# A change to a kernel

A Trainium2 kernel in raw Bass. Each change is traced through the code before it is run; then its result is given, and at the end why.

## The inputs

From the reference program:

~~~python
kernel_name = 'mk_seq_postln_d1_jaxref_r4_5f6fe2'
~~~

The reference program's inputs, by name, type and shape:

~~~text
L0_attn_x: float32 [2, 2048, 256]
L0_attn_Wq: float32 [256, 1024]
L0_attn_Wk: float32 [256, 1024]
L0_attn_Wv: float32 [256, 1024]
L0_attn_Wproj: float32 [1024, 256]
L0_attn_q_rms_w: float32 [64]
L0_attn_k_rms_w: float32 [64]
L0_attn_omega: float32 [16]
L0_attn_u: float32 [16, 64]
L0_ffn_w1_w: float32 [1024, 256]
L0_ffn_w1_s: float32 [1024]
L0_ffn_w2_w: float32 [1024, 256]
L0_ffn_w2_s: float32 [1024]
L0_ffn_h1_w: float32 [1024, 1024]
L0_ffn_h1_s: float32 [1024]
L0_ffn_h2_w: float32 [1024, 1024]
L0_ffn_h2_s: float32 [1024]
L0_ffn_w3_w: float32 [256, 1024]
L0_ffn_w3_s: float32 [256]
~~~

## The kernel

This version passes the check below. Parts that the changes do not touch are left out, as marked.

~~~python
import concourse.bass as bass
from concourse import mybir
from contextlib import ExitStack
F32 = mybir.dt.float32
F32R = mybir.dt.float32r
ACT = mybir.ActivationFunctionType
ALU = mybir.AluOpType
AX = mybir.AxisListType
B, T, C = 2, 2048, 256
H, D = 16, 64
HID = 1024
P = 128
TT = T // P
KC = C // P
QB = 512
NQB = T // QB
TQ = QB // P
NEG = -1.0e30
EPS_RMS, EPS_U, EPS_LN = 1e-5, 1e-6, 1e-5
CQ, CK, CG, CV = 0, D, 2 * D, 2 * D + 1
WCOLS = 3 * D + 2
ONE = WCOLS - 1
R_BIAS, R_SHIFT = D, 96
UNITS = [(qb, kt) for qb in range(NQB) for kt in range(TQ * (qb + 1))]
MAXES = [(qt, kc) for qt in range(TT) for kc in range(qt // TQ + 1)]
NU, NM = len(UNITS), len(MAXES)
LAG = 2
PR = 4
NPJ = TT // 2
# ... lines 30 to 76 stand in the diff
    with ctx:
        def sb(name, shape, dt=F32):
            return ctx.enter_context(nc.sbuf_tensor(name, shape, dt))
        def pb(name):
            return ctx.enter_context(nc.psum_tensor(name, [P, 512], F32))
        def sem(name):
            return ctx.enter_context(nc.semaphore(name))
        ident = sb("ident", [P, P])
# ... lines 85 to 88 left out
        acc = sb("acc", [P, TT, C])
        xt_hi = sb("xt_hi", [P, KC, T], F32R)
        xt_lo = sb("xt_lo", [P, KC, T], F32R)
        w_in = sb("w_in", [P, KC, WCOLS])
# ... lines 93 to 99 stand in the diff
        q_twice = [sb(f"q_twice{i}", [P, T], F32R) for i in range(2)]
        k_ext = [sb(f"k_ext{i}", [P, T], F32R) for i in range(2)]
        q_ext = [sb(f"q_ext{i}", [P, T], F32R) for i in range(2)]
        q_max = [sb(f"q_max{i}", [P, T], F32R) for i in range(2)]
        bias = [sb(f"bias{i}", [P, TT, NQB]) for i in range(2)]
        away = sb("away", [P, TT, NQB])
# ... lines 106 to 110 left out
        wp_in = sb("wp_in", [P, C])
        wp_hi = sb("wp_hi", [P, C], F32R)
        wp_lo = sb("wp_lo", [P, C], F32R)
        sumsq = sb("sumsq", [P, 2, TT])
        mean_sq = sb("mean_sq", [P, 2, TT])
        rs = sb("rs", [P, 2, TT])
        power = sb("power", [P, 2 * TT])
# ... lines 118 to 122 left out
        recip = sb("recip", [P, TQ])
# ... lines 124 to 126 left out
        omega_eff = sb("omega_eff", [P, H])
        slopes = sb("slopes", [P, H])
        u_gate = sb("u_gate", [P, H, D])
        u_norm = sb("u_norm", [P, 2, H])
        half = sb("half", [P, H])
        one = sb("one", [P, KC])
# ... lines 133 to 139 left out
        ps_y = pb("ps_y")
        s_par = sem("s_par")
        s_cg = sem("s_cg")
        s_cv = sem("s_cv")
        s_ce = sem("s_ce")
# ... lines 145 to 151 stand in the diff
        wp_load = sem("wp_load")
        wp_done = sem("wp_done")
        pj_full = sem("pj_full")
        pj_free = sem("pj_free")
        sq_done = sem("sq_done")
        ss_part = sem("ss_part")
        ms_done = sem("ms_done")
        rs_done = sem("rs_done")
        nrm = sem("nrm")
        gate = sem("gate")
        gate_e = sem("gate_e")
        tok_done = sem("tok_done")
# ... lines 164 to 170 stand in the diff
        st_full = sem("st_full")
        ex_done = sem("ex_done")
        pv_done = sem("pv_done")
        rc_done = sem("rc_done")
        y_done = sem("y_done")
        ym_full = sem("ym_full")
        ym_free = sem("ym_free")
        yt_done = sem("yt_done")
        bn_done = sem("bn_done")
        lnv_done = sem("lnv_done")
# ... lines 181 to 199 stand in the diff
            for w, src in ((rms_in[:, 0, :], q_rms_w), (rms_in[:, 1, :], k_rms_w), (omega_eff[:], omega),
                           (u_gate[:].rearrange("p h d -> p (h d)"), u.rearrange("h d -> (h d)"))):
                sp.dma_start(w, src.partition_broadcast(P)).then_inc(s_par, 16)
            def load_weights(n, h):
                sp.wait_ge(w_done, 1 + 2 * n)
# ... lines 205 to 236 stand in the diff
            def link(ins):
                made[0] += 1
                ins.then_inc(s_cg, 1)
                gp.wait_ge(s_cg, made[0])
            link(nc.gpsimd.memset(ident[:], 0.0))
            link(nc.gpsimd.memset(mask_f[:], 0.0))
            link(nc.gpsimd.memset(k_tok[:], 0.0))
            link(nc.gpsimd.memset(q_tok[:], 0.0))
            link(nc.gpsimd.memset(y_tok[:], 0.0))
            link(nc.gpsimd.memset(power[:], -0.5))
# ... lines 247 to 253 stand in the diff
                link(nc.gpsimd.memset(slopes[:, h:h + 1], 2.0 ** (-0.5 * (h + 1))))
            link(nc.gpsimd.affine_select(out=ident[:], in_=ident[:], compare_op=ALU.not_equal, fill=1.0, base=0,
                                        pattern=[[-1, P]], channel_multiplier=1))
            link(nc.gpsimd.affine_select(out=mask_f[:, 0, :], in_=mask_f[:, 0, :], compare_op=ALU.is_ge, fill=NEG,
# ... lines 258 to 271 left out
                               allow_small_or_imprecise_dtypes=True))
            assert made[0] == GP_CONSTANTS
            gp.wait_ge(s_cv, 2)
# ... lines 275 to 336 stand in the diff
                        off = max(0, kt - TQ * qb) * P
# ... lines 338 to 369 stand in the diff
                e, s, z, p, r = (g[:, i, :] for i in (1, 2, 3, 4, 5))
                link(nc.vector.tensor_scalar(s, e, 2.0, None, ALU.add))
                link(nc.vector.reciprocal(r, s))
# ... lines 373 to 381 left out
            def link(ins):
                count[0] += 1
                ins.then_inc(s_cv, 1)
                dve.wait_ge(s_cv, count[0])
# ... lines 386 to 409 left out
            dve.sem_inc(wg_done, 1)
            dve.sem_inc(ms_done, 1)
            dve.sem_inc(gate, 1)
            dve.sem_inc(tr_free, 1)
            dve.sem_inc(mx_free, 2)
            dve.sem_inc(nm_done, 1)
            dve.sem_inc(y_done, 1)
# ... lines 417 to 474 stand in the diff
                        cols = slice((i // 2) * QB, (i // 2 + 1) * QB)
                        dve.wait_ge(qk_hi, 1 + 2 * NQB * m + i + 1)
                        dst, hi = ((k_split[s][D:P, cols], k_ext[s]), (q_ext[s][0:D, cols], q_max[s]))[i % 2]
                        nc.vector.tensor_tensor(dst, ps_t[0:D, :], hi[0:D, cols].bitcast(F32), ALU.subtract).then_inc(tr_free, 1)
                    if step[0] == "max":
                        v = step[1]
                        qt, kc = MAXES[v]
                        width = min(QB, (qt + 1) * P - kc * QB)
                        dve.wait_ge(mx_full, NM * m + v + 1)
                        if v == 0:
                            dve.wait_ge(nm_done, 1 + NQB * m)
                        nc.vector.tensor_reduce(maxes[:, qt, kc:kc + 1], ps_m[v % 2][:, 0:width], AX.X, ALU.max).then_inc(mx_free, 1)
                    if step[0] == "negmax":
                        qb = step[1]
                        dve.wait_ge(mx_free, 2 + NM * m + group_end(qb))
                        nc.vector.tensor_reduce(neg_max[:, qb * TQ:(qb + 1) * TQ], maxes[:, qb * TQ:(qb + 1) * TQ, 0:qb + 1],
                                                AX.X, ALU.max, negate=True).then_inc(nm_done, 1)
                    if step[0] == "shift":
                        qb = step[1]
                        dve.wait_ge(tr_full, 1 + NTR * m + 2 * NQB + qb + 1)
                        nc.vector.tensor_copy(q_ext[s][R_SHIFT:R_SHIFT + 1, qb * QB:(qb + 1) * QB],
                                              ps_t[R_SHIFT:R_SHIFT + 1, :]).then_inc(tr_free, 1)
                    if step[0] == "divide":
                        qb = step[1]
                        pv = ps_v[:, 0:TQ * (D + 1)].rearrange("p (t c) -> p t c", t=TQ)
                        dve.wait_ge(pv_done, BEFORE + NU * n + len([1 for q, _ in UNITS if q <= qb]))
                        dve.wait_ge(y_done, 1 + NQB * n + qb)
                        nc.vector.reciprocal(recip[:], pv[:, :, D]).then_inc(rc_done, 1)
                        dve.wait_ge(rc_done, NQB * n + qb + 1)
                        nc.vector.tensor_tensor(y_tok[:, qb * TQ:(qb + 1) * TQ, second * D:(second + 1) * D],
                                                pv[:, :, 0:D], recip[:].unsqueeze(2).broadcast_to([P, TQ, D]), ALU.mult).then_inc(y_done, 1)
# ... lines 506 to 537 stand in the diff
            pe.sem_inc(pj_full, 1)
# ... lines 539 to 563 stand in the diff
                        diag = kt >= TQ * qb
# ... lines 565 to 571 stand in the diff
                        k = slice(kt * P, (kt + 1) * P)
                        nc.tensor.matmul(out, k_split[second][:, k], q_twice[second][:, q], start=True, stop=False)
                        last = nc.tensor.matmul(out, k_ext[second][:, k], q_ext[second][:, q], start=False, stop=not diag)
# ... lines 575 to 577 left out
                    if step[0] == "values":
                        u_ = step[1]
                        qb, kt = UNITS[u_]
                        pe.wait_ge(ex_done, BEFORE + NU * n + u_ + 1)
                        if kt == 0:
                            pe.wait_ge(y_done, 1 + NQB * n + qb)
# ... lines 584 to 599 stand in the diff
                                                 [((xt_hi[:, k, tok], xt_lo[:, k, tok]), (w_hi[:, k, :], w_lo[:, k, :]))
                                                  for k in range(KC)])
                        last.then_inc(pj_full, 1)
                    if step[0] == "turn":
                        i = step[1]
                        if i == 0:
                            pe.wait_ge(gate, 1 + GATE * (m + 1))
                        pe.wait_ge(tr_free, 1 + NTR * m + i)
# ... lines 608 to 611 left out
                    if step[0] == "max":
                        v = step[1]
                        qt, kc = MAXES[v]
                        if kc == 0 and qt % TQ == 0:
                            pe.wait_ge(qk_hi, 1 + 2 * NQB * m + 2 * (qt // TQ) + 2)
                        pe.wait_ge(mx_free, 2 + NM * m + v + 1 - 2)
# ... lines 618 to 624 left out
                    if step[0] == "shift":
                        qb = step[1]
                        pe.wait_ge(nm_done, 1 + NQB * m + qb + 1)
                        pe.wait_ge(tr_free, 1 + NTR * m + 2 * NQB + qb)
                        for t in range(TQ):
                            col = neg_max[:, qb * TQ + t:qb * TQ + t + 1]
                            last = nc.tensor.matmul(ps_t[:, t * P:(t + 1) * P], col.broadcast_to([P, P]), ident_r[:],
                                                    start=True, stop=True)
# ... lines 633 to 651 stand in the diff
NT = NTOK // P
STAGES = 4
AR = 4
# ... lines 655 to 657 left out
        last = nc.tensor.matmul(out, a, c, start=i == 0, stop=i == len(terms) - 1)
    return last
def stage_target(item, half, table):
    hi, lo, row, narrow = table[item]
# ... lines 662 to 665 left out
def ffn_up(nc, x1_dram, w1_w, w1_s, w2_w, w2_s, h1_w, h1_s, a_dram):
    ctx = ExitStack()
    with ctx:
        def sb(name, shape, dt=F32):
            return ctx.enter_context(nc.sbuf_tensor(name, shape, dt))
        def pb(name):
            return ctx.enter_context(nc.psum_tensor(name, [P, 512], F32))
        def sem(name):
            return ctx.enter_context(nc.semaphore(name))
        ident = sb("up_ident", [P, P])
# ... lines 676 to 698 left out
        xt_hi = sem("up_xt_hi")
# ... lines 700 to 730 left out
        def _(sp):
# ... lines 732 to 744 left out
        def _(gp):
# ... lines 746 to 750 left out
        def _(act):
# ... lines 752 to 760 left out
            def turn_x(i):
                for e in range(2):
                    act.wait_ge(xt_full, 2 * i + e + 1)
                    nc.scalar.activation(x_hi[:, :, 2 * e * P:2 * (e + 1) * P],
                                         ps_t[e][:].rearrange("p (k t) -> p k t", k=KC), ACT.Copy).then_inc(xt_hi, 1)
# ... lines 766 to 781 left out
        def _(dve):
# ... lines 783 to 792 left out
            def turn_x(i):
                for e in range(2):
                    dve.wait_ge(xt_hi, 2 * i + e + 1)
                    cut = slice(2 * e * P, 2 * (e + 1) * P)
                    nc.vector.tensor_tensor(x_lo[:, :, cut], ps_t[e][:].rearrange("p (k t) -> p k t", k=KC),
                                            x_hi[:, :, cut].bitcast(F32), ALU.subtract).then_inc(xt_free, 1)
# ... lines 799 to 810 left out
        def _(pe):
# ... lines 812 to 821 left out
            def turn_x(i):
                pe.wait_ge(x_load, 16 * (i + 1))
                for e in range(2):
                    pe.wait_ge(xt_free, 2 * i + e + 1)
                    for k in range(KC):
                        for t in range(2):
                            last = nc.tensor.transpose(ps_t[e][:, (2 * k + t) * P:(2 * k + t + 1) * P],
                                                       x_tok[:, 2 * e + t, k * P:(k + 1) * P], ident[:])
                    last.then_inc(xt_full, 1)
# ... lines 831 to 852 left out
def ffn_down(nc, a_dram, x1_dram, h2_w, h2_s, w3_w, w3_s, out):
    ctx = ExitStack()
    with ctx:
        def sb(name, shape, dt=F32):
            return ctx.enter_context(nc.sbuf_tensor(name, shape, dt))
        def pb(name):
            return ctx.enter_context(nc.psum_tensor(name, [P, 512], F32))
        def sem(name):
            return ctx.enter_context(nc.semaphore(name))
        ident = sb("dn_ident", [P, P])
# ... lines 863 to 875 left out
        rs = sb("dn_rs", [P, 2, NT])
        power = sb("dn_power", [P, NT])
# ... lines 878 to 897 left out
        bn_done = sem("dn_bn_done")
        var_done = sem("dn_var_done")
        rs_done = sem("dn_rs_done")
        ln_done = sem("dn_ln_done")
# ... lines 902 to 1083 left out
~~~

## The check

Each version is built for the chip and then run in the instruction-level simulator with its race detector on. The run must end, and the outputs must be finite and agree with the reference within bounds. A version can fail by a data race, a semaphore race, a deadlock, NaN or inf, wrong values, a read of memory that it has not written, or a refusal by the build. The simulator fills memory that was never written with NaN and refuses most reads of bytes that still belong to an earlier tile.

## Change 1, to the kernel above

~~~diff
--- before.py
+++ after.py
@@ -30,47 +30,57 @@
 NTR = 2 * NQB + NQB
 NYM = 3
 NXT = TT // 2
-YMB = NXT + (H // 2) * NQB * NYM
-GATE = 24
+PAIRS = H // 2
+OUTS = NQB * NYM
+GATE = 23
+GP_CONSTANTS = 20 + H + 2
 BEFORE = 2 * NU
-GP_CONSTANTS = 22 + H
 def group_end(qb):
     return sum(1 for qt, _ in MAXES if qt // TQ <= qb)
-def segment_steps(main, prep, second):
-    steps = []
-    prep_at = {}
-    if prep:
-        for j in range(NPJ):
-            prep_at.setdefault(j, []).append(("project", j))
-        prep_at.setdefault(8, []).append(("square",))
-        prep_at.setdefault(11, []).append(("sumsq",))
-        prep_at.setdefault(17, []).append(("normalise",))
-        for i in range(2 * NQB):
-            prep_at.setdefault(19 + i, []).append(("turn", i))
-        v = 0
-        first, last = 22, NU - 1
-        for qb in range(NQB):
-            n = group_end(qb) - v
-            for w in range(n):
-                at = first + (v + w) * (last - first) // (NM - 1)
-                at = max(at, 19 + 2 * qb + 2)
-                prep_at.setdefault(at, []).append(("max", v + w))
-            v += n
-            prep_at.setdefault(at, []).append(("negmax", qb))
-            prep_at.setdefault(min(max(at + 1, 19 + 2 * NQB), NU + 1), []).append(("shift", qb))
-    for u in range(NU + LAG + 1):
-        if main and u < NU:
+def segment_steps(main, turned, projected, more, odd, new_x):
+    extra = []
+    if turned:
+        extra += [(0.0, ("values in",)), (0.0, ("bias",))]
+        extra += [(0.01 + 0.03 * i, ("turn", i)) for i in range(2 * NQB)]
+        last_turn = 0.01 + 0.03 * (2 * NQB - 1)
+        for v, (qt, kc) in enumerate(MAXES):
+            qb = qt // TQ
+            at = max(0.10 + 0.84 * v / (NM - 1), 0.01 + 0.03 * (2 * qb + 1) + 0.02)
+            extra.append((at, ("max", v)))
+            if v + 1 == group_end(qb):
+                extra.append((at, ("negmax", qb)))
+                extra.append((max(at + 0.02, last_turn + 0.02 + 0.001 * qb), ("shift", qb)))
+    if new_x:
+        extra += [(0.005 + 0.028 * j, ("new x", j)) for j in range(NXT)]
+    if projected:
+        extra += [(0.26 + 0.025 * j, ("project", j)) for j in range(NPJ)]
+        extra += [(0.47, ("square",)), (0.56, ("sumsq",)), (0.57, ("power",)), (0.72, ("gate a",)), (0.75, ("gate exp",)),
+                  (0.79, ("gate b",)), (0.86, ("gate c",))]
+    if more:
+        extra += [(0.60, ("weights",))]
+    if main and not odd:
+        extra += [(0.12, ("output weights",))]
+    extra.sort(key=lambda e: e[0])
+    if not main:
+        return [step for _, step in extra]
+    length = [min(TQ, TQ * (qb + 1) - kt) for qb, kt in UNITS]
+    total = sum(length)
+    steps, done, outs = [], 0, []
+    for u in range(NU + LAG):
+        if u < NU:
             steps.append(("scores", u))
-        if main and LAG <= u < NU + LAG:
+            done += length[u]
+        if u >= LAG:
             steps.append(("values", u - LAG))
             qb, kt = UNITS[u - LAG]
             if kt == TQ * (qb + 1) - 1:
                 steps.append(("divide", qb))
-                if second:
-                    for i in range(NYM):
-                        prep_at.setdefault(min(u + 1 + i, NU + LAG), []).append(("out", qb, i))
-        if main or prep:
-            steps.extend(prep_at.get(u, []))
+                if odd:
+                    outs += [(u + 1 + 2 * i, ("out", qb, i)) for i in range(NYM)]
+        while outs and (outs[0][0] <= u or u == NU + LAG - 1):
+            steps.append(outs.pop(0)[1])
+        while extra and (extra[0][0] * total <= done or u == NU + LAG - 1):
+            steps.append(extra.pop(0)[1])
     return steps
 def attention(nc, x, wq, wk, wv, wproj, q_rms_w, k_rms_w, omega, u, x1_dram):
     ctx = ExitStack()
@@ -93,7 +103,9 @@
         w_hi = sb("w_hi", [P, KC, WCOLS], F32R)
         w_lo = sb("w_lo", [P, KC, WCOLS], F32R)
         wg_tmp = sb("wg_tmp", [P, KC, D])
-        raw = [sb(f"raw{i}", [P, TT, WCOLS]) for i in range(2)]
+        raw = sb("raw", [P, TT, WCOLS])
+        values = [sb(f"values{i}", [P, TT, D + 1]) for i in range(2)]
+        x_rows = [sb(f"x_rows{i}", [P, 2, C]) for i in range(2)]
         k_tok = sb("k_tok", [P, TT, P])
         q_tok = sb("q_tok", [P, TT, P])
         k_split = [sb(f"k_split{i}", [P, T], F32R) for i in range(2)]
@@ -145,7 +157,10 @@
         s_pw = sem("s_pw")
         s_const = sem("s_const")
         x_in = sem("x_in")
+        xr_in = [sem(f"xr_in{i}") for i in range(2)]
         w_load = sem("w_load")
+        v_in = sem("v_in")
+        bias_done = sem("bias_done")
         wg_t = sem("wg_t")
         wg_done = sem("wg_done")
         w_done = sem("w_done")
@@ -164,7 +179,7 @@
         tr_full = sem("tr_full")
         tr_free = sem("tr_free")
         qk_hi = sem("qk_hi")
-        dup = [sem(f"dup{i}") for i in range(NQB)]
+        dup = [[sem(f"dup{i}{qb}") for qb in range(NQB)] for i in range(2)]
         mx_full = sem("mx_full")
         mx_free = sem("mx_free")
         nm_done = sem("nm_done")
@@ -181,19 +196,42 @@
         lnr_done = sem("lnr_done")
         ln_done = sem("ln_done")
         x1_out = sem("x1_out")
-        def over_heads(eng, segment, begin, end):
-            with eng.Fori(0, B) as b:
-                begin(b)
-                segment(b, None, 0, 0, 0)
-                with eng.Fori(0, H // 2 - 1) as hp:
-                    segment(b, 2 * hp, 2 * hp + 1, 0, hp)
-                    segment(b, 2 * hp + 1, 2 * hp + 2, 1, hp)
-                hp = H // 2 - 1
-                segment(b, 2 * hp, 2 * hp + 1, 0, hp)
-                segment(b, 2 * hp + 1, None, 1, hp)
-                end(b)
-        def steps_of(main, prep, second):
-            return segment_steps(main is not None, prep is not None, second == 1)
+        class Segment:
+            def __init__(self, main, turned, projected, h_projected, w, h_w, slot, pair=0, hp=0, ym=0, yt=0, ym_last=0, new_x=False):
+                self.main, self.turned, self.projected, self.h_projected = main, turned, projected, h_projected
+                self.w, self.h_w, self.slot, self.other = w, h_w, slot, 1 - slot
+                self.pair, self.hp, self.ym, self.yt, self.ym_last, self.new_x = pair, hp, ym, yt, ym_last, new_x
+                self.steps = segment_steps(main is not None, turned is not None, projected is not None,
+                                           w is not None, slot == 1, new_x)
+        def over_heads(eng, begin, segment, end):
+            begin()
+            segment(Segment(None, None, 0, 0, 1, 1, 1))
+            segment(Segment(None, 0, 1, 1, 2, 2, 1))
+            def pair_of(first, hp, batch):
+                g = 2 * (first + hp)
+                ym = NXT * (batch + 1) + OUTS * (first + hp)
+                yt = NXT * (batch + 1) + NQB * (first + hp)
+                h = 2 * hp
+                segment(Segment(g, g + 1, g + 2, h + 2, g + 3, h + 3, 0, first + hp, hp, ym, yt, ym))
+                return g, h, ym, yt
+            for batch in range(B):
+                first = batch * PAIRS
+                with eng.Fori(0, PAIRS - 2) as hp:
+                    g, h, ym, yt = pair_of(first, hp, batch)
+                    segment(Segment(g + 1, g + 2, g + 3, h + 3, g + 4, h + 4, 1, first + hp, hp, ym, yt, ym))
+                hp = PAIRS - 2
+                g, h, ym, yt = pair_of(first, hp, batch)
+                more = batch + 1 < B
+                segment(Segment(g + 1, g + 2, g + 3, h + 3, g + 4 if more else None, 0, 1, first + hp, hp, ym, yt, ym))
+                hp = PAIRS - 1
+                g, ym, yt = g + 2, ym + OUTS, yt + NQB
+                if more:
+                    segment(Segment(g, g + 1, g + 2, 0, g + 3, 1, 0, first + hp, hp, ym + NXT, yt + NXT, ym, new_x=True))
+                    segment(Segment(g + 1, g + 2, g + 3, 1, g + 4, 2, 1, first + hp, hp, ym + NXT, yt + NXT, ym))
+                else:
+                    segment(Segment(g, g + 1, None, 0, None, 0, 0, first + hp, hp, ym, yt, ym))
+                    segment(Segment(g + 1, None, None, 0, None, 0, 1, first + hp, hp, ym, yt, ym))
+                end(batch)
         block = ctx.enter_context(nc.Block())
         @block.sync
         def _(sp):
@@ -205,32 +243,46 @@
                 for dst, src in ((CQ, wq), (CK, wk), (CV, wv)):
                     sp.dma_start(w_in[:, :, dst:dst + D],
                                  src[:, bass.ds(h * D, D)].rearrange("(k p) d -> p k d", p=P)).then_inc(w_load, 16)
-            def begin(b):
-                sp.wait_ge(x1_out, 16 * b + 1)
-                sp.dma_start(acc[:], x[bass.ds(b * T, T), :].rearrange("(t p) c -> p t c", p=P)).then_inc(x_in, 16)
-            def segment(b, main, prep, second, hp):
-                if prep is not None:
-                    n = b * H + prep
-                    load_weights(n, prep)
-                if second == 0 and main is not None:
-                    pair = b * (H // 2) + hp
-                    sp.wait_ge(wp_done, 1 + 2 * pair)
-                    sp.dma_start(wp_in[:], wproj[bass.ds(hp * P, P), :]).then_inc(wp_load, 16)
-                if prep is not None:
-                    s = (1 - second) if main is not None else 0
-                    for qc in range(NQB):
+            def load_x_rows(batch, ym, j):
+                if j >= 2:
+                    sp.wait_ge(ym_full, 1 + ym + j - 1)
+                row = batch * T + 2 * j * P
+                sp.dma_start(x_rows[j % 2][:], x[row:row + 2 * P, :].rearrange("(t p) c -> p t c", p=P)).then_inc(xr_in[j % 2], 16)
+            def load_acc(batch):
+                sp.dma_start(acc[:], x[batch * T:(batch + 1) * T, :].rearrange("(t p) c -> p t c", p=P)).then_inc(x_in, 16)
+            def begin():
+                load_weights(0, 0)
+                for j in range(NXT):
+                    load_x_rows(0, 0, j)
+                load_acc(0)
+            def segment(sg):
+                if sg.main is not None and sg.slot == 0:
+                    sp.wait_ge(wp_done, 1 + 2 * sg.pair)
+                    sp.dma_start(wp_in[:], wproj[bass.ds(sg.hp * P, P), :]).then_inc(wp_load, 16)
+                if sg.new_x:
+                    for j in range(2):
+                        load_x_rows(1, sg.ym - NXT, j)
+                for qc in range(NQB):
+                    if sg.turned is not None:
+                        n, s = sg.turned, sg.other
                         cols = slice(qc * QB, (qc + 1) * QB)
                         sp.wait_ge(qk_hi, 1 + 2 * NQB * n + 2 * qc + 1)
-                        sp.dma_start(k_split[s][0:D, cols].bitcast(F32), k_ext[s][0:D, cols].bitcast(F32)).then_inc(dup[qc], 16)
+                        sp.dma_start(k_split[s][0:D, cols].bitcast(F32), k_ext[s][0:D, cols].bitcast(F32)).then_inc(dup[s][qc], 16)
                         sp.wait_ge(qk_hi, 1 + 2 * NQB * n + 2 * qc + 2)
-                        sp.dma_start(q_twice[s][0:D, cols].bitcast(F32), q_max[s][0:D, cols].bitcast(F32)).then_inc(dup[qc], 16)
-                        sp.dma_start(q_twice[s][D:P, cols].bitcast(F32), q_max[s][0:D, cols].bitcast(F32)).then_inc(dup[qc], 16)
-            def end(b):
-                sp.wait_ge(ln_done, b + 1)
-                sp.dma_start(x1_dram[bass.ds(b * T, T), :].rearrange("(t p) c -> p t c", p=P), acc[:]).then_inc(x1_out, 16)
-            sp.sem_inc(x1_out, 1)
-            over_heads(sp, segment, begin, end)
-            sp.wait_ge(x1_out, 16 * B + 1)
+                        sp.dma_start(q_twice[s][0:D, cols].bitcast(F32), q_max[s][0:D, cols].bitcast(F32)).then_inc(dup[s][qc], 16)
+                        sp.dma_start(q_twice[s][D:P, cols].bitcast(F32), q_max[s][0:D, cols].bitcast(F32)).then_inc(dup[s][qc], 16)
+                    if sg.new_x and qc < NQB - 1:
+                        for j in range(2):
+                            load_x_rows(1, sg.ym - NXT, 2 + 2 * qc + j)
+                if sg.w is not None:
+                    load_weights(sg.w, sg.h_w)
+            def end(batch):
+                sp.wait_ge(ln_done, batch + 1)
+                sp.dma_start(x1_dram[batch * T:(batch + 1) * T, :].rearrange("(t p) c -> p t c", p=P), acc[:]).then_inc(x1_out, 16)
+                sp.wait_ge(x1_out, 16 * (batch + 1))
+                if batch + 1 < B:
+                    load_acc(batch + 1)
+            over_heads(sp, begin, segment, end)
         @block.gpsimd
         def _(gp):
             made = [0]
@@ -247,7 +299,7 @@
             link(nc.gpsimd.memset(half[:], 0.5))
             link(nc.gpsimd.memset(one[:], 1.0))
             for i in range(2):
-                link(nc.gpsimd.memset(raw[i][:, :, ONE:ONE + 1], 1.0))
+                link(nc.gpsimd.memset(values[i][:, :, D:D + 1], 1.0))
             link(nc.gpsimd.memset(w_in[:, :, CG:CG + 1], 0.0))
             link(nc.gpsimd.memset(w_in[:, :, ONE:ONE + 1], 0.0))
             for h in range(H):
@@ -275,62 +327,67 @@
             nc.gpsimd.tensor_tensor(u_norm[:, 1, :], u_norm[:, 0, :], half[:], ALU.pow).then_inc(s_pw, 1)
             gp.sem_inc(w_done, 1)
             gp.sem_inc(wp_done, 1)
-            def begin(b):
-                pass
-            def segment(b, main, prep, second, hp):
-                for step in steps_of(main, prep, second):
-                    if step == ("project", 0):
-                        n = b * H + prep
-                        gp.wait_ge(w_load, 48 * (n + 1))
-                        gp.wait_ge(wg_done, n + 2)
-                        gp.wait_ge(pj_full, 1 + NPJ * n)
-                        nc.gpsimd.tensor_tensor(w_hi[:], w_in[:], one[:].unsqueeze(2).broadcast_to([P, KC, WCOLS]), ALU.mult).then_inc(w_done, 1)
-                        gp.wait_ge(w_done, 1 + 2 * n + 1)
-                        nc.gpsimd.tensor_tensor(w_lo[:], w_in[:], w_hi[:].bitcast(F32), ALU.subtract).then_inc(w_done, 1)
+            def split_weights(n):
+                gp.wait_ge(w_load, 48 * (n + 1))
+                gp.wait_ge(wg_done, n + 2)
+                gp.wait_ge(pj_full, 1 + NPJ * n)
+                nc.gpsimd.tensor_tensor(w_hi[:], w_in[:], one[:].unsqueeze(2).broadcast_to([P, KC, WCOLS]), ALU.mult).then_inc(w_done, 1)
+                gp.wait_ge(w_done, 1 + 2 * n + 1)
+                nc.gpsimd.tensor_tensor(w_lo[:], w_in[:], w_hi[:].bitcast(F32), ALU.subtract).then_inc(w_done, 1)
+            def begin():
+                split_weights(0)
+            def segment(sg):
+                for step in sg.steps:
+                    if step[0] == "weights":
+                        split_weights(sg.w)
+                    if step[0] == "values in":
+                        n = sg.turned
+                        gp.wait_ge(pj_free, 1 + NPJ * (n + 1))
+                        gp.wait_ge(pv_done, BEFORE + NU * (n - 1))
+                        nc.gpsimd.tensor_tensor(values[sg.other][:, :, 0:D], raw[:, :, CV:CV + D],
+                                                one[:, 0:1].unsqueeze(2).broadcast_to([P, TT, D]), ALU.mult).then_inc(v_in, 1)
                     if step[0] == "square":
-                        s = (1 - second) if main is not None else 0
-                        n = b * H + prep
+                        n = sg.projected
                         gp.wait_ge(pj_free, 1 + NPJ * (n + 1))
-                        gp.wait_ge(tr_free, 1 + NTR * n)
-                        nc.gpsimd.tensor_tensor(k_tok[:, :, 0:D], raw[s][:, :, CK:CK + D],
-                                                raw[s][:, :, CK:CK + D], ALU.mult)
-                        nc.gpsimd.tensor_tensor(q_tok[:, :, 0:D], raw[s][:, :, CQ:CQ + D],
-                                                raw[s][:, :, CQ:CQ + D], ALU.mult).then_inc(sq_done, 1)
-                    if step[0] == "sumsq":
-                        n = b * H + prep
+                        if sg.turned is not None:
+                            gp.wait_ge(tr_free, 1 + NTR * sg.turned + 2 * NQB)
+                        nc.gpsimd.tensor_tensor(k_tok[:, :, 0:D], raw[:, :, CK:CK + D], raw[:, :, CK:CK + D], ALU.mult)
+                        nc.gpsimd.tensor_tensor(q_tok[:, :, 0:D], raw[:, :, CQ:CQ + D], raw[:, :, CQ:CQ + D], ALU.mult).then_inc(sq_done, 1)
+                    if step[0] == "power":
+                        n = sg.projected
                         gp.wait_ge(ms_done, n + 2)
                         nc.gpsimd.tensor_tensor(rs[:].rearrange("p a t -> p (a t)"),
                                                 mean_sq[:].rearrange("p a t -> p (a t)"), power[:],
                                                 ALU.pow).then_inc(rs_done, 1)
-                    if step == ("scores", 2) and second == 0:
-                        pair = b * (H // 2) + hp
-                        gp.wait_ge(wp_load, 16 * (pair + 1))
-                        gp.wait_ge(ym_full, 1 + YMB * b + NXT + NQB * NYM * hp)
+                    if step[0] == "output weights":
+                        gp.wait_ge(wp_load, 16 * (sg.pair + 1))
+                        gp.wait_ge(ym_full, 1 + sg.ym_last)
                         nc.gpsimd.tensor_tensor(wp_hi[:], wp_in[:], one[:, 0:1].broadcast_to([P, C]), ALU.mult).then_inc(wp_done, 1)
-                        gp.wait_ge(wp_done, 1 + 2 * pair + 1)
+                        gp.wait_ge(wp_done, 1 + 2 * sg.pair + 1)
                         nc.gpsimd.tensor_tensor(wp_lo[:], wp_in[:], wp_hi[:].bitcast(F32), ALU.subtract).then_inc(wp_done, 1)
-            def end(b):
-                gp.wait_ge(lnv_done, b + 1)
+            def end(batch):
+                gp.wait_ge(lnv_done, batch + 1)
                 nc.gpsimd.tensor_tensor(ln_rs[:], ln_rs[:], power[:, 0:TT], ALU.pow).then_inc(lnr_done, 1)
-            over_heads(gp, segment, begin, end)
+            over_heads(gp, begin, segment, end)
         @block.scalar
         def _(act):
             nc.scalar.preload_act_table(ACT.Exp)
             act.wait_ge(s_cv, 4)
             nc.scalar.activation(g[:, 1, :], g[:, 0, :], ACT.Exp).then_inc(s_ce, 1)
             act.sem_inc(pj_free, 1)
+            act.sem_inc(v_in, 1)
             act.sem_inc(qk_hi, 1)
             act.sem_inc(ex_done, BEFORE)
-            def begin(b):
+            def turn_x(j, ym):
+                act.wait_ge(ym_full, 1 + ym + j + 1)
+                nc.scalar.activation(xt_hi[:, :, j * 2 * P:(j + 1) * 2 * P],
+                                     ps_y[:].rearrange("p (k t) -> p k t", k=KC), ACT.Copy).then_inc(yt_done, 1)
+            def begin():
                 for j in range(NXT):
-                    act.wait_ge(ym_full, 1 + YMB * b + j + 1)
-                    nc.scalar.activation(xt_hi[:, :, j * 2 * P:(j + 1) * 2 * P],
-                                         ps_y[:].rearrange("p (k t) -> p k t", k=KC), ACT.Copy).then_inc(yt_done, 1)
-            def segment(b, main, prep, second, hp):
-                n = None if main is None else b * H + main
-                m = None if prep is None else b * H + prep
-                sp_ = (1 - second) if main is not None else 0
-                for step in steps_of(main, prep, second):
+                    turn_x(j, 0)
+            def segment(sg):
+                n, slot = sg.main, sg.slot
+                for step in sg.steps:
                     if step[0] == "scores":
                         u_ = step[1]
                         qb, kt = UNITS[u_]
@@ -338,32 +395,32 @@
                         act.wait_ge(st_full, NU * n + u_ + 1)
                         act.wait_ge(pv_done, BEFORE + NU * n + u_ + 1 - PR)
                         nc.scalar.activation(exps[:, u_ % PR, off:QB], ps_s[u_ % 2][:, off:QB], ACT.Exp,
-                                             bias=bias[second][:, kt, qb:qb + 1]).then_inc(ex_done, 1)
+                                             bias=bias[slot][:, kt, qb:qb + 1]).then_inc(ex_done, 1)
+                    if step[0] == "new x":
+                        turn_x(step[1], sg.ym - NXT)
                     if step[0] == "project":
-                        j = step[1]
+                        m, j = sg.projected, step[1]
                         act.wait_ge(pj_full, 1 + NPJ * m + j + 1)
                         if j == 0:
-                            act.wait_ge(pv_done, BEFORE + NU * (m - 1))
-                        nc.scalar.activation(raw[sp_][:, 2 * j:2 * j + 2, 0:ONE],
+                            act.wait_ge(gate, 1 + GATE * m)
+                            act.wait_ge(v_in, 1 + m)
+                        nc.scalar.activation(raw[:, 2 * j:2 * j + 2, 0:ONE],
                                              ps_p[:, 0:2 * WCOLS].rearrange("p (t c) -> p t c", t=2)[:, :, 0:ONE],
                                              ACT.Copy).then_inc(pj_free, 1)
-                    if step[0] == "normalise":
-                        act.wait_ge(gate, 1 + GATE * m + 3)
+                    if step[0] == "gate exp":
+                        act.wait_ge(gate, 1 + GATE * sg.projected + 3)
                         nc.scalar.activation(g[:, 1, :], g[:, 0, :], ACT.Exp).then_inc(gate_e, 1)
                     if step[0] == "turn":
-                        i = step[1]
+                        m, i = sg.turned, step[1]
                         cols = slice((i // 2) * QB, (i // 2 + 1) * QB)
-                        dst = (k_ext, q_max)[i % 2][sp_]
+                        dst = (k_ext, q_max)[i % 2][sg.other]
                         act.wait_ge(tr_full, 1 + NTR * m + i + 1)
                         nc.scalar.activation(dst[:, cols], ps_t[:], ACT.Copy).then_inc(qk_hi, 1)
                     if step[0] == "out" and step[2] == 0:
                         qb = step[1]
-                        act.wait_ge(ym_full, 1 + YMB * b + NXT + NQB * NYM * hp + NYM * qb + 1)
+                        act.wait_ge(ym_full, 1 + sg.ym + NYM * qb + 1)
                         nc.scalar.activation(yt_hi[:], ps_y[:], ACT.Copy).then_inc(yt_done, 1)
-            def end(b):
-                pass
-            over_heads(act, segment, begin, end)
-        YTB = NXT + (H // 2) * NQB
+            over_heads(act, begin, segment, lambda batch: None)
         @block.vector
         def _(dve):
             def softplus(link, x_ap, out_ap):
@@ -417,58 +474,67 @@
             dve.sem_inc(ym_free, 1)
             dve.sem_inc(nrm, 1)
             dve.wait_ge(s_const, 1)
-            def begin(b):
+            def turn_x(j, yt):
+                dve.wait_ge(yt_done, yt + j + 1)
+                cols = slice(j * 2 * P, (j + 1) * 2 * P)
+                nc.vector.tensor_tensor(xt_lo[:, :, cols], ps_y[:].rearrange("p (k t) -> p k t", k=KC),
+                                        xt_hi[:, :, cols].bitcast(F32), ALU.subtract).then_inc(ym_free, 1)
+            def gate_weights(n, h):
+                dve.wait_ge(w_load, 48 * (n + 1))
+                dve.wait_ge(wg_done, n + 1)
+                nc.vector.tensor_tensor(wg_tmp[:], w_in[:, :, CK:CK + D],
+                                        u_gate[:, bass.ds(h, 1), :].broadcast_to([P, KC, D]), ALU.mult).then_inc(wg_t, 1)
+                dve.wait_ge(wg_t, n + 1)
+                nc.vector.tensor_reduce(w_in[:, :, CG:CG + 1], wg_tmp[:], AX.X, ALU.add).then_inc(wg_done, 1)
+            def begin():
+                gate_weights(0, 0)
                 for j in range(NXT):
-                    dve.wait_ge(yt_done, YTB * b + j + 1)
-                    cols = slice(j * 2 * P, (j + 1) * 2 * P)
-                    nc.vector.tensor_tensor(xt_lo[:, :, cols], ps_y[:].rearrange("p (k t) -> p k t", k=KC),
-                                            xt_hi[:, :, cols].bitcast(F32), ALU.subtract).then_inc(ym_free, 1)
-            def segment(b, main, prep, second, hp):
-                n = None if main is None else b * H + main
-                m = None if prep is None else b * H + prep
-                s = (1 - second) if main is not None else 0
-                for step in steps_of(main, prep, second):
-                    if step == ("project", 0):
-                        dve.wait_ge(w_load, 48 * (m + 1))
-                        dve.wait_ge(wg_done, m + 1)
-                        nc.vector.tensor_tensor(wg_tmp[:], w_in[:, :, CK:CK + D],
-                                                u_gate[:, bass.ds(prep, 1), :].broadcast_to([P, KC, D]), ALU.mult).then_inc(wg_t, 1)
-                        dve.wait_ge(wg_t, m + 1)
-                        nc.vector.tensor_reduce(w_in[:, :, CG:CG + 1], wg_tmp[:], AX.X, ALU.add).then_inc(wg_done, 1)
+                    turn_x(j, 0)
+            def segment(sg):
+                n, second = sg.main, sg.slot
+                m, s = sg.turned, sg.other
+                gcount = [0]
+                def glink(ins):
+                    gcount[0] += 1
+                    ins.then_inc(gate, 1)
+                    dve.wait_ge(gate, 1 + GATE * sg.projected + gcount[0])
+                for step in sg.steps:
+                    if step[0] == "weights":
+                        gate_weights(sg.w, sg.h_w)
+                    if step[0] == "new x":
+                        turn_x(step[1], sg.yt - NXT)
+                    if step[0] == "bias":
+                        dve.wait_ge(gate, 1 + GATE * (m + 1))
+                        dve.wait_ge(ex_done, BEFORE + NU * (m - 1))
+                        nc.vector.tensor_tensor(bias[s][:], away[:], k_tok[:, :, R_BIAS:R_BIAS + 1].broadcast_to([P, TT, NQB]),
+                                                ALU.mult).then_inc(bias_done, 1)
                     if step[0] == "sumsq":
-                        dve.wait_ge(sq_done, m + 1)
+                        dve.wait_ge(sq_done, sg.projected + 1)
                         nc.vector.tensor_reduce(sumsq[:, 0, :], k_tok[:, :, 0:D], AX.X, ALU.add)
                         nc.vector.tensor_reduce(sumsq[:, 1, :], q_tok[:, :, 0:D], AX.X, ALU.add).then_inc(ss_part, 1)
-                        dve.wait_ge(ss_part, m + 1)
+                        dve.wait_ge(ss_part, sg.projected + 1)
                         nc.vector.tensor_scalar(mean_sq[:], sumsq[:], 1.0 / D, EPS_RMS, ALU.mult, ALU.add).then_inc(ms_done, 1)
-                    if step[0] == "normalise":
-                        dve.wait_ge(rs_done, m + 1)
-                        gcount = [0]
-                        def glink(ins):
-                            gcount[0] += 1
-                            ins.then_inc(gate, 1)
-                            dve.wait_ge(gate, 1 + GATE * m + gcount[0])
-                        glink(nc.vector.tensor_tensor(q_tok[:, :, 0:D], raw[s][:, :, CQ:CQ + D],
+                    if step[0] == "gate a":
+                        dve.wait_ge(rs_done, sg.projected + 1)
+                        glink(nc.vector.tensor_tensor(q_tok[:, :, 0:D], raw[:, :, CQ:CQ + D],
                                                       rs[:, 1, :].unsqueeze(2).broadcast_to([P, TT, D]), ALU.mult))
-                        glink(nc.vector.tensor_tensor(g[:, 6, :], raw[s][:, :, CG], rs[:, 0, :], ALU.mult))
+                        glink(nc.vector.tensor_tensor(g[:, 6, :], raw[:, :, CG], rs[:, 0, :], ALU.mult))
                         glink(nc.vector.scalar_tensor_tensor(g[:, 0, :], g[:, 6, :], -1.0, g[:, 6, :], ALU.mult, ALU.min))
-                        glink(nc.vector.tensor_tensor(k_tok[:, :, 0:D], raw[s][:, :, CK:CK + D],
+                    if step[0] == "gate b":
+                        glink(nc.vector.tensor_tensor(k_tok[:, :, 0:D], raw[:, :, CK:CK + D],
                                                       rs[:, 0, :].unsqueeze(2).broadcast_to([P, TT, D]), ALU.mult))
                         glink(nc.vector.tensor_tensor(q_tok[:, :, 0:D], q_tok[:, :, 0:D],
                                                       qk_w[:].unsqueeze(1).broadcast_to([P, TT, D]), ALU.mult))
-                        dve.wait_ge(gate_e, m + 1)
+                    if step[0] == "gate c":
+                        dve.wait_ge(gate_e, sg.projected + 1)
                         softplus(glink, g[:, 6, :], g[:, 7, :])
                         c, jc = k_tok[:, :, R_BIAS], k_tok[:, :, R_BIAS + 2]
-                        glink(nc.vector.tensor_scalar(c, g[:, 7, :], omega_eff[:, bass.ds(prep, 1)], None, ALU.mult))
+                        glink(nc.vector.tensor_scalar(c, g[:, 7, :], omega_eff[:, bass.ds(sg.h_projected, 1)], None, ALU.mult))
                         glink(nc.vector.tensor_tensor(jc, c, key_no[:], ALU.mult))
                         nc.vector.tensor_copy(c_hi[:], c)
                         glink(nc.vector.tensor_copy(jc_hi[:], jc))
-                        dve.wait_ge(ex_done, BEFORE + NU * (m - 1))
-                        nc.vector.tensor_tensor(bias[s][:], away[:], c.unsqueeze(2).broadcast_to([P, TT, NQB]), ALU.mult)
                         nc.vector.tensor_tensor(k_tok[:, :, R_BIAS + 1], c, c_hi[:].bitcast(F32), ALU.subtract)
                         glink(nc.vector.tensor_tensor(k_tok[:, :, R_BIAS + 3], jc, jc_hi[:].bitcast(F32), ALU.subtract))
-                        while gcount[0] < GATE:
-                            glink(nc.vector.tensor_copy(g[:, 9, 0:1], g[:, 7, 0:1]))
                         assert gcount[0] == GATE
                     if step[0] == "turn":
                         i = step[1]
@@ -506,32 +572,34 @@
                     if step[0] == "out":
                         qb, i = step[1], step[2]
                         if i == 0:
-                            dve.wait_ge(yt_done, YTB * b + NXT + NQB * hp + qb + 1)
+                            dve.wait_ge(yt_done, sg.yt + qb + 1)
                             nc.vector.tensor_tensor(yt_lo[:], ps_y[:], yt_hi[:].bitcast(F32), ALU.subtract).then_inc(ym_free, 1)
                         else:
                             t0 = qb * TQ + 2 * (i - 1)
-                            dve.wait_ge(ym_full, 1 + YMB * b + NXT + NQB * NYM * hp + NYM * qb + i + 1)
+                            if qb == 0 and i == 1:
+                                dve.wait_ge(x_in, 16)
+                            dve.wait_ge(ym_full, 1 + sg.ym + NYM * qb + i + 1)
                             nc.vector.tensor_tensor(acc[:, t0:t0 + 2, :], acc[:, t0:t0 + 2, :],
                                                     ps_y[:].rearrange("p (t c) -> p t c", t=2), ALU.add).then_inc(ym_free, 1)
-            def end(b):
-                dve.wait_ge(ym_free, 1 + YMB * (b + 1))
+            def end(batch):
+                dve.wait_ge(ym_free, 1 + NXT * B + OUTS * PAIRS * (batch + 1))
                 for t in range(TT):
                     last = nc.vector.bn_stats(stats[:, t, :], acc[:, t, :])
                 last.then_inc(bn_done, 1)
-                dve.wait_ge(bn_done, 2 * b + 1)
-                nc.vector.memset(recip[:], 1.0)
+                dve.wait_ge(bn_done, 2 * batch + 1)
                 for t in range(TT):
                     last = nc.vector.bn_aggr(mean_var[:, t, :], stats[:, t, :])
                 last.then_inc(bn_done, 1)
-                dve.wait_ge(bn_done, 2 * b + 2)
+                dve.wait_ge(bn_done, 2 * batch + 2)
                 nc.vector.tensor_scalar(ln_rs[:], mean_var[:, :, 1], EPS_LN, None, ALU.add).then_inc(lnv_done, 1)
-                dve.wait_ge(lnr_done, b + 1)
+                dve.wait_ge(lnr_done, batch + 1)
                 for t in range(TT):
                     last = nc.vector.tensor_scalar(acc[:, t, :], acc[:, t, :], mean_var[:, t, 0:1], ln_rs[:, t:t + 1],
                                                    ALU.subtract, ALU.mult)
                 last.then_inc(ln_done, 1)
-                dve.wait_ge(ln_done, b + 1)
-            over_heads(dve, segment, begin, end)
+                if batch + 1 < B:
+                    dve.wait_ge(x_in, 16 * (batch + 2))
+            over_heads(dve, begin, segment, end)
         @block.tensor
         def _(pe):
             pe.wait_ge(s_const, 1)
@@ -539,25 +607,28 @@
             pe.sem_inc(tr_full, 1)
             pe.sem_inc(ym_full, 1)
             pe.sem_inc(pv_done, BEFORE)
-            def begin(b):
-                pe.wait_ge(x_in, 16 * (b + 1))
+            def turn_x(j, ym, batch):
+                pe.wait_ge(xr_in[j % 2], 16 * (NXT // 2 * batch + j // 2 + 1))
+                pe.wait_ge(ym_free, 1 + ym + j)
+                for k in range(KC):
+                    for t in range(2):
+                        last = nc.tensor.transpose(ps_y[:, (2 * k + t) * P:(2 * k + t + 1) * P],
+                                                   x_rows[j % 2][:, t, k * P:(k + 1) * P], ident[:])
+                last.then_inc(ym_full, 1)
+            def begin():
                 for j in range(NXT):
-                    pe.wait_ge(ym_free, 1 + YMB * b + j)
-                    for k in range(KC):
-                        for t in range(2):
-                            last = nc.tensor.transpose(ps_y[:, (2 * k + t) * P:(2 * k + t + 1) * P],
-                                                       acc[:, 2 * j + t, k * P:(k + 1) * P], ident[:])
-                    last.then_inc(ym_full, 1)
+                    turn_x(j, 0, 0)
             def split_product(out, pairs):
                 terms = [(a, c) for (ah, al), (ch, cl) in pairs for a, c in ((ah, ch), (ah, cl), (al, ch))]
                 for i, (a, c) in enumerate(terms):
                     last = nc.tensor.matmul(out, a, c, start=i == 0, stop=i == len(terms) - 1)
                 return last
-            def segment(b, main, prep, second, hp):
-                n = None if main is None else b * H + main
-                m = None if prep is None else b * H + prep
-                s = (1 - second) if main is not None else 0
-                for step in steps_of(main, prep, second):
+            def segment(sg):
+                n, second = sg.main, sg.slot
+                m, s = sg.turned, sg.other
+                for step in sg.steps:
+                    if step[0] == "new x":
+                        turn_x(step[1], sg.ym - NXT, 1)
                     if step[0] == "scores":
                         u_ = step[1]
                         qb, kt = UNITS[u_]
@@ -565,7 +636,10 @@
                         off = max(0, kt - TQ * qb) * P
                         if kt == 0:
                             pe.wait_ge(tr_free, 1 + NTR * n + 2 * NQB + qb + 1)
-                            pe.wait_ge(dup[qb], 48 * (n + 1))
+                            pe.wait_ge(dup[second][qb], 48 * (sg.pair + 1))
+                        if u_ == 0:
+                            pe.wait_ge(v_in, 1 + n + 1)
+                            pe.wait_ge(bias_done, n + 1)
                         pe.wait_ge(ex_done, BEFORE + NU * n + u_ + 1 - 2)
                         out = ps_s[u_ % 2][:, off:QB]
                         q = slice(qb * QB + off, (qb + 1) * QB)
@@ -584,16 +658,18 @@
                         for t in range(max(0, kt - TQ * qb), TQ):
                             last = nc.tensor.matmul(ps_v[:, t * (D + 1):(t + 1) * (D + 1)],
                                                     exps[:, u_ % PR, t * P:(t + 1) * P],
-                                                    raw[second][:, kt, CV:CV + D + 1],
+                                                    values[second][:, kt, :],
                                                     start=(kt == 0 and t == 0), stop=(kt == TQ * qb + t),
                                                     skip_group_check=True)
                         last.then_inc(pv_done, 1)
                     if step[0] == "project":
-                        j = step[1]
+                        j, p = step[1], sg.projected
                         if j == 0:
-                            pe.wait_ge(w_done, 1 + 2 * (m + 1))
-                            pe.wait_ge(ym_free, 1 + YMB * b + NXT)
-                        pe.wait_ge(pj_free, 1 + NPJ * m + j)
+                            pe.wait_ge(w_done, 1 + 2 * (p + 1))
+                            pe.wait_ge(ym_free, 1 + NXT)
+                            if sg.new_x:
+                                pe.wait_ge(ym_free, 1 + sg.ym)
+                        pe.wait_ge(pj_free, 1 + NPJ * p + j)
                         for t in range(2):
                             tok = slice((2 * j + t) * P, (2 * j + t + 1) * P)
                             last = split_product(ps_p[:, t * WCOLS:(t + 1) * WCOLS],
@@ -633,19 +709,19 @@
                         last.then_inc(tr_full, 1)
                     if step[0] == "out":
                         qb, i = step[1], step[2]
-                        pe.wait_ge(ym_free, 1 + YMB * b + NXT + NQB * NYM * hp + NYM * qb + i)
+                        pe.wait_ge(ym_free, 1 + sg.ym + NYM * qb + i)
                         if i == 0:
                             pe.wait_ge(y_done, 1 + NQB * n + qb + 1)
                             for t in range(TQ):
                                 last = nc.tensor.transpose(ps_y[:, t * P:(t + 1) * P], y_tok[:, qb * TQ + t, :], ident[:])
                         else:
                             if qb == 0:
-                                pe.wait_ge(wp_done, 1 + 2 * (b * (H // 2) + hp + 1))
+                                pe.wait_ge(wp_done, 1 + 2 * (sg.pair + 1))
                             for t in range(2):
                                 tok = slice((2 * (i - 1) + t) * P, (2 * (i - 1) + t + 1) * P)
                                 last = split_product(ps_y[:, t * C:(t + 1) * C], [((yt_hi[:, tok], yt_lo[:, tok]), (wp_hi[:], wp_lo[:]))])
                         last.then_inc(ym_full, 1)
-            over_heads(pe, segment, begin, lambda b: None)
+            over_heads(pe, begin, segment, lambda batch: None)
 NTOK = 512
 NBLK = B * T // NTOK
 OC = HID // P
~~~

### Trace

1. Hunks in order.
   - Constants and `segment_steps`: GATE 24→23, `YMB` gone, steps placed by fractions of score length.
   - Buffers: `raw` single; `values` ×2 and `x_rows` ×2 new.
   - Semaphores: `xr_in`, `v_in`, `bias_done`, and `dup` per slot.
   - `over_heads`: batches unrolled, `Segment` carries main, turned, projected and w (three heads ahead).
   - Sync: x rows, `acc` load, dups, weights.
   - GpSimd: `split_weights`, "values in", "power", "output weights".
   - Scalar: `turn_x`, raw writes.
   - Vector: `gate_weights`, "bias", gate a/b/c, `end`.
   - Tensor: `turn_x` from `x_rows`, `values` operand, new waits.

2. Space and names. One `raw` is 16·194·4 = 12416 bytes per partition. `values` takes 2·16·65·4 = 8320 and `x_rows` 2·2·256·4 = 4096, together 12416. SBUF growth is zero. Eight semaphores are added to a few dozen. `GP_CONSTANTS` stays 22+H, and the two ones-memsets move to `values[i][:, :, D:D + 1]`, which the value matmul reads as column D.

3. GATE. Gate a has 3 links, gate b 2, gate c 4 besides `softplus`. `assert gcount[0] == GATE` then needs 14 in `softplus`. Its body is partly left out; the old padding loop only shows at most 15. The printed lines do not contradict 14.

4. Head numbering. Prologue: project 0 with w 1, then turn 0, project 1, w 2. Fori trip 0: main 0/turned 1/projected 2/w 3, then 1/2/3/4. Trip 5 ends with main 11, projected 13, w 14. hp=6: 12/13/14/15, then 13/14/15/16 with `h_w` 0. hp=7: 14/15/16 (h 0)/17 (h 1), then 15/16/17/18 (h 2). Batch 1 opens with g=16, projected 18 (h 2), w 19 (h 3). In batch 1, w stops at 31 and the last three segments carry None for it. Every head occurs once per role, and slot equals head parity.

5. Can `raw` be overwritten early? ACT waits `gate, 1 + GATE * m` and `v_in, 1 + m`. For m=2 the first means gates 0 and 1 are complete, so CQ, CK and CG have been read. With the initial 1, `v_in` 3 means values of heads 0 and 1 are copied. The GpSimd squares precede the gate through `sq_done` and `rs_done`. These waits cover all readers of `raw`.

6. `values[other]` for head n is rewritten after `pv_done, BEFORE + NU * (n - 1)`, so heads up to n-2 have finished. PE waits `v_in, 1 + n + 1` at unit 0. For n=0 that is 2: the initial 1 plus one copy. ACT's initial increment precedes GpSimd's through `pj_free`, so no other increment can meet this wait.

7. Does the moved bias read stale or overwritten gates? It waits `gate, 1 + GATE * (m + 1)` and `ex_done` through head m-2. `square` writes only columns 0:D of `k_tok`, so R_BIAS stays put; the next writer is gate c, at 0.86 on the same Vector queue, which the Trainium skill states is strict FIFO, with completed gate waits between. PE waits `bias_done, n + 1` before unit 0, and ACT reads bias only after `st_full`.

8. `k_tok` and `q_tok` against the transposes. Square waits `tr_free, 1 + NTR * turned + 2 * NQB`: all eight turns drained. Gate c follows square by way of `sq_done`, `ms_done`, `rs_done`, `gate` and `gate_e`, so R_BIAS columns are also safe.

9. Step order. Lengths total 10+26+42+58 = 136. After unit 0, done is 4, or 0.029: "values in", "bias" and turn 0 come out (and new x 0 where present). Turns end at 0.22, the first shift is at 0.24, the last max at 0.94 and last shift at 0.96. Max 0 of each block comes 0.02 after its q turn. `ps_t` use therefore stays in count order 0..11. At u = NU+LAG-1 both lists are flushed, the final three outs included.

10. `ps_y` counts. Initial 1, eight begin turns, then 12 per pair. Pair 6 starts at 80; pair 7 has `ym` 92, passed as 100 with `ym_last` 92. New x uses `sg.ym - NXT` = 92, filling 92..99; outs fill 100..111. Batch 1 starts at 16+96 = 112. `yt`: pair 7 base 36, new x to 44, outs to 48, and batch 1 starts at 16+32 = 48. The `end` wait is 1+16+96 = 113, then 209. All agree.

11. `x_rows`. Load j=2 waits `ym_full` 1+ym+1, when turn j=0 is complete. Batch 1 loads 0 and 1 have no direct wait; `x_rows[0]` and `[1]` were last read by turns 6 and 7, which the first project followed (`ym_free, 1 + NXT`), and Sync had since waited on `qk_hi` results descending from it. PE waits 16·(4+j//2+1), correct for four loads per buffer per batch.

12. Can new x deadlock with the dups on Sync? Loads 2 and 3 follow `qk_hi` of turns 0 and 1 (0.01, 0.04), while PE needs them at 0.061 and 0.089. Loads 4 and 5 follow turns 2 and 3 (0.07, 0.10), needed at 0.117. Loads 6 and 7 follow turns 4 and 5 (0.13, 0.16), needed at 0.173. The turns' own waits name no count that Sync raises, and each row load follows only turns that stand before the new x step that needs it, so each wait points backward.

13. Is `xt_hi` rewritten under a projection? The previous project lies in an earlier PE segment; the Trainium skill states that matmuls complete in program order, and ACT waits for the later transposes' `ym_full`. The projection of head 16 waits `ym_free, 1 + sg.ym` = 101, after all eight low parts.

14. Weights. `load_weights(n)` waits for split n-1; `split_weights(n)` waits `wg_done, n + 2` and `pj_full, 1 + NPJ * n`. The load follows the turns at 0.22 and the split is at 0.60; project 0 of that head is a segment later. "Output weights" waits for the prior pair's outs by `ym_last`, and PE waits `1 + 2 * (sg.pair + 1)`.

15. `dup[s][qc]` gains 48 per head in a slot, and head n is number n//2 there: `48 * (sg.pair + 1)`. Head n+2's copies follow turns issued after head n's scores, so they cannot meet head n's wait.

16. Batch end. Removed: the `recip` memset and the final `ln_done` wait. `bn_aggr` still waits `bn_done`. Vector waits `x_in` 32; Sync issues that load after `ln_done` and `x1_out` 16, so `acc` is neither read nor rewritten early. GpSimd's `lnr_done` comes from its own `end`, after splits whose Vector side is already done. Sync's final wait is `x1_out` 32, matching the dropped initial 1.

17. Weighing. No fault remains in the printed lines. The riskiest new access is the ACT write into the single `raw` while the previous head's values may be uncopied; `act.wait_ge(v_in, 1 + m)` closes it. The residual doubt is the hidden link count of `softplus`. The forecast is that the version should pass.

Verdict before the run: it passes the check (chance of passing: 82 in 100).

### Result

The version passed the check.

## Why change 1 passed

A near version failed with a semaphore race:

~~~text
SemaphoreRace: SP (I-533) increments semaphore 131:dup1 from 1488 to 1504 and is not ordered after PE (I-15438)'s wait for it >= 1488, which can be met by SP (I-511) (incremented it to 1456), SP (I-513) (incremented it to 1472), SP (I-514) (incremented it to 1488) and also by SP (I-513) (incremented it to 1472), SP (I-514) (incremented it to 1488) and this update: on hardware the wait may pass after either.
~~~

From that version to this one:

~~~diff
--- before.py
+++ after.py
@@ -180,5 +180,5 @@
         tr_free = sem("tr_free")
         qk_hi = sem("qk_hi")
-        dup = [sem(f"dup{i}") for i in range(NQB)]
+        dup = [[sem(f"dup{i}{qb}") for qb in range(NQB)] for i in range(2)]
         mx_full = sem("mx_full")
         mx_free = sem("mx_free")
@@ -268,8 +268,8 @@
                         cols = slice(qc * QB, (qc + 1) * QB)
                         sp.wait_ge(qk_hi, 1 + 2 * NQB * n + 2 * qc + 1)
-                        sp.dma_start(k_split[s][0:D, cols].bitcast(F32), k_ext[s][0:D, cols].bitcast(F32)).then_inc(dup[qc], 16)
+                        sp.dma_start(k_split[s][0:D, cols].bitcast(F32), k_ext[s][0:D, cols].bitcast(F32)).then_inc(dup[s][qc], 16)
                         sp.wait_ge(qk_hi, 1 + 2 * NQB * n + 2 * qc + 2)
-                        sp.dma_start(q_twice[s][0:D, cols].bitcast(F32), q_max[s][0:D, cols].bitcast(F32)).then_inc(dup[qc], 16)
-                        sp.dma_start(q_twice[s][D:P, cols].bitcast(F32), q_max[s][0:D, cols].bitcast(F32)).then_inc(dup[qc], 16)
+                        sp.dma_start(q_twice[s][0:D, cols].bitcast(F32), q_max[s][0:D, cols].bitcast(F32)).then_inc(dup[s][qc], 16)
+                        sp.dma_start(q_twice[s][D:P, cols].bitcast(F32), q_max[s][0:D, cols].bitcast(F32)).then_inc(dup[s][qc], 16)
                     if sg.new_x and qc < NQB - 1:
                         for j in range(2):
@@ -637,5 +637,5 @@
                         if kt == 0:
                             pe.wait_ge(tr_free, 1 + NTR * n + 2 * NQB + qb + 1)
-                            pe.wait_ge(dup[qb], 48 * (n + 1))
+                            pe.wait_ge(dup[second][qb], 48 * (sg.pair + 1))
                         if u_ == 0:
                             pe.wait_ge(v_in, 1 + n + 1)
~~~

The place where it most easily breaks is the count for the duplicated q and k columns. With the turns moved to the start of the segment (they stood from unit 19 on), Sync issues head n+1's copies while PE may not yet have reached head n's wait at a later query block.

In the near version both heads used `dup[qc]`, and PE waited `dup[qb], 48 * (n + 1)`. The message shows it for dup1: PE's wait for 1488 = 48·31 is head 30's. SP I-511, I-513 and I-514 bring the count to 1456, 1472 and 1488, and SP I-533 raises it to 1504 without being ordered after that wait. I-533 is likely head 31's first copy. The wait could be met with one of head 30's own copies missing and the later one counted in its place.

The passing version separates them: `dup[s][qc]` with `dup[second][qb], 48 * (sg.pair + 1)`. The next increment of one semaphore is then two heads later. Those copies wait `qk_hi` of head n+2, whose turns PE issues in the segment where n+1 is main, after all of head n's waits. The rule is the message's; the Trainium skill says likewise that DMAs in flight sharing one semaphore can fill each other's count.

On a chip. No chip run of this version is shown, and a pass in the simulator leaves that open.

The trace in hindsight. The forecast was right. Step 15 decided it: one count per slot, 48 per head, with head n+2's copies behind turns issued after head n's scores. The near version's message shows what the shared count does.

Step 9 is false in one detail: "Max 0 of each block comes 0.02 after its q turn." The 0.02 is only the floor in `at = max(...)`, and the other term is larger each time: the first maxes of the four blocks stand at 0.10, 0.186, 0.358 and 0.617, and their q turns at 0.04, 0.10, 0.16 and 0.22. Each max still follows its turn, so the order that the step needs holds.

Step 3 rested on the left-out `softplus` body; 23 − 9 = 14 links, and the build passing its assert settles that. Step 11's ordering for batch 1's first two row loads, argued through a chain of waits, is settled for the checker by the pass.

To carry over. When a change lets one queue issue the next item's DMAs before the consumer has waited for the current item's, check that every increment of the next item on the semaphore that the current wait counts is ordered after that wait or after the increments that the wait counts.
